# A change to a kernel

A Trainium2 kernel in Tile for eight cores. Each change is traced through the code before it is run; then its result is given, and at the end why.

## The inputs

From the reference program:

~~~python
kernel_name = 'mk_adj_preln_d4_adj_r2_753952'
~~~

The reference program's inputs, by name, type and shape, before any split over the cores:

~~~text
x: bfloat16 [1354, 256]
adj: bfloat16 [1354, 1354]
L0_gnn_Wq: bfloat16 [256, 256]
L0_gnn_bq: bfloat16 [256]
L0_gnn_Wk: bfloat16 [256, 256]
L0_gnn_bk: bfloat16 [256]
L0_gnn_Wv: bfloat16 [256, 256]
L0_gnn_bv: bfloat16 [256]
L1_gnn_W_sa: bfloat16 [256, 256]
L1_gnn_a_sa: bfloat16 [1, 512]
L1_gnn_W_gcnb: bfloat16 [256, 256]
L1_gnn_b_gcnb: bfloat16 [256]
L1_gnn_Wa: bfloat16 [1, 512]
L1_gnn_ba: bfloat16 [1]
L1_gnn_Wb: bfloat16 [1, 512]
L1_gnn_bb: bfloat16 [1]
L2_gnn_W: bfloat16 [256, 256]
L2_gnn_b: bfloat16 [256]
L3_gnn_W: bfloat16 [256, 256]
L3_gnn_U: bfloat16 [256, 256]
~~~

## The kernel

This version passes the check below.

~~~python
import numpy as np
import ml_dtypes
import concourse.bass as bass
from concourse import mybir
BF = mybir.dt.bfloat16
F32 = mybir.dt.float32
AF = mybir.ActivationFunctionType
OP = mybir.AluOpType
AX = mybir.AxisListType
N, D, NC = 1354, 256, 8
Q = 170
NT = (96, 74)
WT = (96, 80)
NCH = (6, 5)
C0 = (0, 6)
C = 11
BIG = 1.0e30
VW = 258
BANKS = ((0, 3), (3, 3), (6, 3), (9, 2))
SBANKS = ((0, 3), (3, 3), (6, 2), (8, 2), (10, 1))
TBANKS = (((0, 5), (5, 5), (10, 1)), ((0, 6), (6, 5)))
ALL = [list(range(NC))]
def input_shard_spec():
    return {}
def _slot_tables():
    pad = np.zeros((128, C), np.float32)
    p = np.arange(128)
    r, a = p // 16, p % 16
    for c in range(5):
        l = 96 + 5 * a + c
        pad[(l >= Q) | (r * Q + l >= N), 6 + c] = -BIG
    own = np.zeros((240, C, Q), np.float32)
    for i in range(Q):
        a_i, c_i = (i // 6, i % 6) if i < 96 else ((i - 96) // 5, 6 + (i - 96) % 5)
        own[112 + a_i, c_i, i] = 1.0
    bf = ml_dtypes.bfloat16
    return pad.astype(bf), own.astype(bf)
def kernel(tc, ins, outs):
    with tc.manual_schedule():
        _body(tc, ins, outs)
def _body(tc, ins, outs):
    nc = tc.nc
    out = outs[0]
    pe, dve, act, pool, sp = nc.tensor, nc.vector, nc.scalar, nc.gpsimd, nc.sync
    pad_np, own_np = _slot_tables()
    pad_d = nc.inline_tensor(pad_np, name="padtab")
    own_d = nc.inline_tensor(own_np, name="owntab")
    pid = sp.partition_id()
    why = "partition_id is 0..7"
    def within(v, lo, hi):
        return nc.s_assert_within(v, lo, hi, skip_runtime_bounds_check_because=why)
    row0 = sp.snap(pid * Q)
    row1 = sp.snap(pid * Q + 96)
    row2 = within(sp.snap(pid * Q + 164 - (pid // 7) * 6), 164, 1348)
    with tc.sbuf_pool(name="sb", bufs=1) as sb, tc.psum_pool(name="ps", bufs=1) as ps:
        def S(shape, dt, name):
            return sb.tile(shape, dt, name=name)
        def bank(name, dt=F32):
            return ps.tile([128, 512 if dt == F32 else 1024], dt, name=name, tag="st", bufs=5)
        def small(name, dt=F32):
            return ps.tile([128, 512 if dt == F32 else 1024], dt, name=name, tag="sm", bufs=3)
        xt = S([96, 2, D], BF, "xt")
        sp.dma_start(out=xt[0:96, 0, :], in_=ins["x"][bass.ds(row0, 96), :])
        sp.dma_start(out=xt[0:68, 1, :], in_=ins["x"][bass.ds(row1, 68), :])
        sp.dma_start(out=xt[68:74, 1, :], in_=ins["x"][bass.ds(row2, 6), :])
        W = {}
        def wtile(nm):
            W[nm] = S([128, 2, D], BF, nm + "_s")
        def loadw(nm, eng):
            if nm not in W:
                wtile(nm)
            eng.dma_start(out=W[nm][:], in_=ins[nm][:, :].rearrange("(k p) f -> p k f", p=128))
        def loadr(nm, n, eng):
            W[nm] = S([1, n], BF, nm + "_s")
            src = ins[nm]
            src = src[:].unsqueeze(0) if len(src.shape) == 1 else src[:, :]
            eng.dma_start(out=W[nm][:], in_=src)
        loadw("L0_gnn_Wq", act)
        loadw("L0_gnn_Wk", act)
        bqc = S([128, 2], BF, "bqc")
        act.dma_start(out=bqc[:], in_=ins["L0_gnn_bq"][:].rearrange("(k p) -> p k", p=128))
        warm_src = S([128, 512], BF, "warm_src")
        dve.memset(warm_src[:], 0.0)
        warm_act = S([1, 2], F32, "warm_act")
        act.activation(warm_act[:, 0:1], warm_src[0:1, 0:1], AF.Exp)
        def warm(n, cols=512):
            w = small("warm")
            for _ in range(n):
                pe.matmul(w[:, 0:cols], warm_src[:, 0:128], warm_src[:, 0:cols], start=True, stop=True)
        loadw("L0_gnn_Wv", act)
        ident = S([128, 128], BF, "ident")
        onesb = S([128, 176], BF, "onesb")
        mhalf = S([128, 2], F32, "mhalf")
        pool.memset(onesb[:], 1.0)
        pool.affine_select(ident[:], onesb[:, 0:128], pattern=[[-1, 128]], compare_op=OP.is_equal,
                           fill=0.0, base=0, channel_multiplier=1)
        pool.memset(mhalf[:], -0.5)
        onesf = S([1, 1], F32, "onesf")
        pool.memset(onesf[:], 1.0)
        ident2 = S([128, 128], BF, "ident2")
        dve.tensor_scalar(ident2[:], ident[:], 2.0, None, OP.mult)
        adjn = S([96, 2, NC * Q], BF, "adjn")
        pool.memset(adjn[:, :, N:NC * Q], 0.0)
        adj = ins["adj"]
        sp.dma_start(out=adjn[0:96, 0, 0:N], in_=adj[bass.ds(row0, 96), :])
        sp.dma_start(out=adjn[0:68, 1, 0:N], in_=adj[bass.ds(row1, 68), :])
        sp.dma_start(out=adjn[68:74, 1, 0:N], in_=adj[bass.ds(row2, 6), :])
        padc = S([128, C], BF, "padc")
        sp.dma_start(out=padc[:], in_=pad_d[:, :])
        loadw("L1_gnn_W_sa", sp)
        loadw("L2_gnn_W", sp)
        bvb = S([96, D], BF, "bvb")
        sp.dma_start(out=bvb[:], in_=ins["L0_gnn_bv"][:].unsqueeze(0).to_broadcast([96, D]))
        wcol = S([128, 3, 4], BF, "wcol")
        loadr("L1_gnn_ba", 1, sp)
        loadr("L1_gnn_bb", 1, sp)
        hn = [S([96, 2, D], BF, f"hn{i}") for i in range(4)]
        yn = S([96, 2, D], BF, "yn")
        ht = {i: S([128, 2, 176], BF, f"ht{i}") for i in (0, 1, 3)}
        gh = [[S([128, NCH[t], VW if i in (0, 3) else D], BF, f"gh{i}{t}") for t in range(2)] for i in range(4)]
        vn = {i: S([96, 2, D], BF, f"vn{i}") for i in (0, 3)}
        gt0 = [S([128, 2, NC, WT[t]], BF, f"gta{t}") for t in range(2)]
        gt3 = [S([128, 2, NC, WT[t]], BF, f"gtd{t}") for t in range(2)]
        go = [S([NT[t], NC, D], BF, f"go{t}") for t in range(2)]
        vn1 = S([96, 2, VW], BF, "vn1")
        gv1 = [S([128, NCH[t], VW], BF, f"gv1{t}") for t in range(2)]
        srn = S([96, 2], F32, "srn")
        gsr = [S([128, NCH[t], 1], F32, f"gsr{t}") for t in range(2)]
        er = S([96, 2], F32, "er")
        rs2 = S([96, 2], F32, "rs2")
        gr2 = [S([128, NCH[t], 1], F32, f"gr2{t}") for t in range(2)]
        dr = S([96, 2], F32, "dr")
        adjb = [S([96, 2, NC, WT[t]], BF, f"adjb{t}") for t in range(2)]
        pool.memset(ht[0][:, :, Q:176], 0.0)
        for t in range(2):
            pool.memset(adjb[1][:, t, :, 74:80], 0.0)
        pool.memset(hn[0][64:96, 1, :], 0.0)
        pool.memset(vn[0][64:96, 1, :], 0.0)
        for t in range(2):
            pool.memset(gh[0][t][:, :, D:VW], 1.0)
        warm(6)
        shared = [g[:, :, 0:D] for gg in gh for g in gg] + [g[:] for g in gt0 + gt3 + go] + [g[:] for g in gv1 + gsr + gr2]
        with tc.collective(replica_groups=ALL, sems=16, shared_outs=shared) as cc:
            sem = list(cc.sems)
            nsem = [0]
            def send(dst, src, pattern, acquire, **sizes):
                s = sem[nsem[0]]
                nsem[0] += 1
                kw = {"sizes": sizes} if sizes else {}
                inc = cc.remote_dma_broadcast_einops(dst, src, remote_sem=s, repeat=pattern, **kw)
                return (s, inc, acquire)
            def send_all(calls):
                s = sem[nsem[0]]
                total, acquires = 0, []
                for f in calls:
                    i0 = nsem[0]
                    _, inc, acq = f()
                    nsem[0] = i0
                    total += inc
                    acquires += acq
                nsem[0] += 1
                return [(s, total, acquires)]
            def arrive(*tokens):
                for s, inc, acquire in tokens:
                    cc.wait_inc(s, inc, acquire=acquire)
            def send_rows(g, h, t):
                w = WT[t]
                return send(g[t][:, :, 0:D], h[0:w, t, :], "R (a c) f -> S (R a) c f", [g[t][:, :, 0:D]], a=16, c=NCH[t])
            def send_t(g, h, t):
                return send(g[t][:], h[:, :, t * 96:t * 96 + WT[t]], "R p k f -> S p k R f", [g[t][:]])
            def key_t(g, k, c):
                t = 0 if c < 6 else 1
                return g[t][:, k].rearrange("p r f -> p (r f)")[:, c - C0[t]::NCH[t]]
            def key_n(g, c):
                t = 0 if c < 6 else 1
                return g[t][:, c - C0[t]]
            ln = {}
            def layernorm(i, src, pre, post, mid=None):
                st, mv, ve, rs, xc = [], [], [], [], []
                ln[i] = (xc, rs)
                for t in range(2):
                    st.append(S([96, 6], F32, f"st{i}{t}"))
                    mv.append(S([96, 2], F32, f"mv{i}{t}"))
                    ve.append(S([96, 1], F32, f"ve{i}{t}"))
                    rs.append(S([96, 1], F32, f"rs{i}{t}"))
                    xc.append(S([96, D], F32, f"xc{i}{t}"))
                def stats(t):
                    dve.bn_stats(st[t][0:NT[t]], src[0:NT[t], t, :])
                def rstd(t):
                    n = NT[t]
                    dve.bn_aggr(mv[t][0:n], st[t][0:n])
                    dve.tensor_scalar(ve[t][0:n], mv[t][0:n, 1:2], 1e-5, None, OP.add)
                    pool.tensor_tensor(rs[t][0:n], ve[t][0:n], mhalf[0:n, 0:1], OP.pow)
                def center(t):
                    n = NT[t]
                    dve.tensor_scalar(xc[t][0:n], src[0:n, t, :], mv[t][0:n, 0:1], 0.0, OP.subtract, OP.max)
                pre(0)
                stats(0)
                rstd(0)
                center(0)
                pre(1)
                stats(1)
                act.mul(hn[i][0:96, 0, :], xc[0][:], rs[0][:])
                send0 = post(0)
                rstd(1)
                if send0:
                    send0()
                center(1)
                if mid:
                    mid()
                dve.tensor_scalar(hn[i][0:74, 1, :], xc[1][0:74], rs[1][0:74], None, OP.mult)
                send1 = post(1)
                if send1:
                    send1()
            def transpose_own(i, t, eng):
                n = NT[t]
                pt = small(f"pt{i}{t}", BF)
                v = pt[:, 0:192].rearrange("p (k f) -> p k f", k=2)
                for k in range(2):
                    pe.transpose(v[:, k, 0:n], hn[i][0:n, t, k * 128:k * 128 + 128], ident[0:n, 0:n])
                dst = ht[i][:, :, t * 96:t * 96 + n]
                if eng is act:
                    act.copy(dst, v[:, :, 0:n])
                else:
                    dve.tensor_copy(dst, v[:, :, 0:n])
            def col_of(row_ap, n, p, off):
                for j in range(n):
                    pe.matmul(p[:, off + j:off + j + 1], row_ap[:, j * 128:(j + 1) * 128], onesb[0:1, 0:1],
                              start=True, stop=True, skip_group_check=True)
            def transpose_w(w, dst, tag, late=False):
                p = small(tag, BF)
                v = p[:, 0:512].rearrange("p (k f) -> p k f", k=2)
                for dk in range(2):
                    for ek in range(2):
                        pe.transpose(v[:, dk, ek * 128:ek * 128 + 128], w[:, ek, dk * 128:dk * 128 + 128], ident[:])
                if late:
                    return lambda: act.copy(dst[:], v)
                act.copy(dst[:], v)
            def matw(lw, rw, dst, scale, tag):
                p = bank(tag)
                v = p[:].rearrange("p (k f) -> p k f", k=2)
                for dk in range(2):
                    for ek in range(2):
                        pe.matmul(v[:, dk, :], lw[:, ek, dk * 128:dk * 128 + 128], rw[:, ek, :],
                                  start=(dk == 0 and ek == 0), stop=(dk == 1 and ek == 1), skip_group_check=True)
                act.mul(dst[:], v, scale)
            def queries(m, hT, t, tag, eng, bias=None):
                n = NT[t]
                p = small(f"{tag}p{t}")
                v = p[:, 0:2 * n].rearrange("p (k f) -> p k f", k=2)
                g = S([128, 2, n], BF, f"{tag}{t}")
                for mk in range(2):
                    for k in range(2):
                        pe.matmul(v[:, mk, :], m[:, k, mk * 128:mk * 128 + 128], hT[:, k, t * 96:t * 96 + n],
                                  start=(mk == 0 and k == 0), stop=(k == 1), skip_group_check=True)
                if bias is None:
                    (act.copy if eng is act else dve.tensor_copy)(g[:], v)
                else:
                    for mk in range(2):
                        if eng is act:
                            act.activation(g[:, mk, :], v[:, mk, :], AF.Identity, bias=bias[:, mk:mk + 1])
                        else:
                            dve.tensor_scalar(g[:, mk, :], v[:, mk, :], bias[:, mk:mk + 1], None, OP.add)
                return g
            def values(i, w, t, p):
                n = NT[t]
                for k in range(2):
                    pe.matmul(p[0:n, t * D:t * D + D], ht[i][:, k, t * 96:t * 96 + n], w[:, k, :],
                              start=(t == 0 and k == 0), stop=(k == 1), skip_group_check=True)
            def values_out(i, t, p, eng):
                n = NT[t]
                (act.copy if eng is act else dve.tensor_copy)(vn[i][0:n, t, :], p[0:n, t * D:t * D + D])
            Wq, Wk = W["L0_gnn_Wq"], W["L0_gnn_Wk"]
            m0 = S([128, 2, D], BF, "m0")
            matw(Wq, Wk, m0, 1.0 / 16.0, "m0p")
            wvT = S([128, 2, D], BF, "wvT")
            c0 = S([128, 2], F32, "c0")
            e_t0, e_h1, e_h2, e_t3 = [], [], [], []
            adjt = S([128, C, Q], BF, "adjt")
            def adj_blocks(t):
                n = NT[t]
                v = adjn[0:n, t, :].rearrange("p (r f) -> p r f", r=NC)
                dve.tensor_copy(adjb[0][0:n, t], v[:, :, 0:96])
                dve.tensor_copy(adjb[1][0:n, t, :, 0:74], v[:, :, 96:Q])
            adjp = [bank(f"adjp{b}", BF) for b in range(4)]
            def adj_tr(b, t):
                c_, nch = BANKS[b]
                n = NT[t]
                for j in range(nch):
                    kt = 0 if c_ + j < 6 else 1
                    src = adjb[kt][0:n, t].rearrange("p r f -> p (r f)")[:, c_ + j - C0[kt]::NCH[kt]]
                    pe.transpose(adjp[b][:, j * Q + t * 96:j * Q + t * 96 + n], src, ident[0:n, 0:n])
            def adj_evac(b, eng):
                c_, nch = BANKS[b]
                d = adjt[:, c_:c_ + nch, :]
                s = adjp[b][:, 0:nch * Q].rearrange("p (c f) -> p c f", f=Q)
                (act.copy if eng is act else dve.tensor_copy)(d, s)
            c0p = small("c0p")
            def post0(t):
                transpose_own(0, t, act)
                if t == 0:
                    wv_out()
                    for m in range(2):
                        for k in range(2):
                            pe.matmul(c0p[:, m:m + 1], Wk[:, k, m * 128:m * 128 + 128], bqc[:, k:k + 1],
                                      start=(m == 0 and k == 0), stop=(m == 1 and k == 1), skip_group_check=True)
                    warm(1)
                else:
                    adj_tr(2, 0)
                    adj_tr(3, 0)
                return lambda: e_t0.append(send_t(gt0, ht[0], t))
            def mid0():
                adj_blocks(0)
                adj_tr(0, 0)
                adj_tr(1, 0)
                warm(1, 256)
            wv_out = transpose_w(W["L0_gnn_Wv"], wvT, "wvp", True)
            warm(2)
            layernorm(0, xt, lambda t: None, post0, mid0)
            adj_blocks(1)
            act.mul(c0[:], c0p[:, 0:2], 1.0 / 16.0)
            adj_tr(0, 1)
            adj_tr(1, 1)
            adj_evac(0, dve)
            adj_evac(1, act)
            g0 = [queries(m0, ht[0], 0, "g0", dve, c0)]
            adj_tr(2, 1)
            adj_tr(3, 1)
            adj_evac(2, dve)
            adj_evac(3, act)
            g0.append(queries(m0, ht[0], 1, "g0", act, c0))
            vp0 = small("vp0")
            for t in range(2):
                values(0, wvT, t, vp0)
            for t in range(2):
                values_out(0, t, vp0, act)
            e_h0 = send_all([lambda t=t: send_rows(gh[0], vn[0], t) for t in range(2)])
            late = ("L1_gnn_W_gcnb", "L3_gnn_W", "L3_gnn_U")
            for nm in late:
                wtile(nm)
                pool.memset(W[nm][:, 0, 0:1], 0.0)
            adjc = S([128, 11, 176], BF, "adjc")
            pool.memset(adjc[:, :, 0:6], 0.0)
            pool.memset(adjc[:, :, 170:176], 1.0)
            pool.memset(adjc[:, 10, :], 0.0)
            ownt = S([128, C, Q], BF, "ownt")
            pool.memset(ownt[:, 0, 0:1], 0.0)
            pool.memset(wcol[:, :, 0:1], 0.0)
            for j, nm in enumerate(("L1_gnn_a_sa", "L1_gnn_Wa", "L1_gnn_Wb")):
                sp.dma_start(out=wcol[:, j, :], in_=ins[nm][:, :].rearrange("o (j p) -> p (o j)", p=128))
            for nm in late:
                loadw(nm, sp)
            loadr("L1_gnn_b_gcnb", D, sp)
            loadr("L2_gnn_b", D, sp)
            sp.dma_start(out=ownt[:], in_=own_d[bass.ds(within(sp.snap(112 - pid * 16), 0, 112), 128), :, :])
            o7 = sp.snap((pid // 7) * 6)
            dst0 = within(sp.snap(6 - o7), 0, 6)
            colv = adj[:, bass.ds(within(sp.snap(row0 - o7), 0, 1184), Q)]
            sp.dma_start(out=adjc[:, 0:10, bass.ds(dst0, Q)],
                         in_=colv[0:1280, :].rearrange("(c p) i -> p c i", p=128))
            sp.dma_start(out=adjc[0:74, 10, bass.ds(dst0, Q)], in_=colv[1280:1354, :])
            for h in (hn[1], hn[2], vn[3]):
                pool.memset(h[64:96, 1, :], 0.0)
            pool.memset(yn[64:96, 1, :], 0.0)
            pool.memset(ht[3][:, :, Q:176], 0.0)
            pool.memset(vn1[64:96, 1, :], 0.0)
            pool.memset(vn1[:, :, D + 1:VW], 0.0)
            pool.memset(srn[:], 0.0)
            pool.memset(rs2[:], 0.0)
            xb = S([96, 2, D], F32, "xb")
            for t in range(2):
                pool.tensor_tensor(xb[0:NT[t], t, :], bvb[0:NT[t], :], xt[0:NT[t], t, :], OP.add)
            def view(tile, t, nch):
                return tile[:, 0:nch * NT[t]].rearrange("p (c f) -> p c f", f=NT[t])
            def open_bank(tag, t, b, lhs, rhs, pads=False):
                c_, nch = TBANKS[t][b]
                n = NT[t]
                st = bank(f"{tag}{t}{b}")
                v = view(st, t, nch)
                pads = pads and c_ + nch > 6
                if pads:
                    pe.matmul(v, ident[:], padc[:, c_:c_ + nch].unsqueeze(2).to_broadcast([128, nch, n]),
                              start=True, stop=False, skip_group_check=True)
                pe.matmul(v, lhs[:], rhs[:, c_:c_ + nch, t * 96:t * 96 + n], start=not pads, stop=False, skip_group_check=True)
                return v
            def softmax(i, s, g, gt):
                pm = [S([128, 2, NT[t]], BF, f"pm{i}{t}") for t in range(2)]
                nm = [S([NT[t], 1], BF, f"nm{i}{t}") for t in range(2)]
                et = [S([128, C, NT[t]], BF, f"et{i}{t}") for t in range(2)]
                def dots(t, b, j0=0, j1=9):
                    c_, nch = TBANKS[t][b]
                    for j in range(j0, min(j1, nch)):
                        for k in range(2):
                            pe.matmul(s[t][b][:, j, :], key_t(gt, k, c_ + j), g[t][:, k, :],
                                      start=False, stop=(j == nch - 1 and k == 1), skip_group_check=True)
                def top(t, b):
                    dve.tensor_reduce(pm[t][:, b, :], s[t][b].rearrange("p c f -> p f c"), AX.X, OP.max)
                def fold():
                    dve.tensor_tensor(pm[0][:, 0, :], s[0][2][:, 0, :], pm[0][:, 0, :], OP.max)
                def flip(t, between=None):
                    p = small(f"mt{i}{t}", BF)
                    for b in range(2):
                        if b and between:
                            between()
                        pe.transpose(p[0:NT[t], b * 128:b * 128 + 128], pm[t][:, b, :], ident[:])
                    return p
                def neg(t, p):
                    dve.tensor_reduce(nm[t][:], p[0:NT[t], 0:256], AX.X, OP.max, negate=True)
                def sub(t, order=range(3)):
                    n = NT[t]
                    for b in order[:len(TBANKS[t])]:
                        nch = TBANKS[t][b][1]
                        pe.matmul(s[t][b], nm[t][:].to_broadcast([n, 128]),
                                  ident[0:n, 0:n].unsqueeze(1).to_broadcast([n, nch, n]),
                                  start=False, stop=True, skip_group_check=True)
                def exp(t, steps=None):
                    for b, j, nch in steps or [(b, 0, nch) for b, (_, nch) in enumerate(TBANKS[t])]:
                        c_ = TBANKS[t][b][0] + j
                        act.activation(et[t][:, c_:c_ + nch, :], s[t][b][:, j:j + nch, :], AF.Exp)
                return et, dots, top, fold, flip, neg, sub, exp
            def rowsum(tag, et, t):
                p = small(tag)
                for c in range(C):
                    pe.matmul(p[0:NT[t], 0:1], et[:, c, :], onesb[:, 0:1], start=(c == 0), stop=(c == C - 1), skip_group_check=True)
                return p
            def gather(p, g, w, chunks, n, q0=0):
                v = p[:, 0:2 * n].rearrange("p (k f) -> p k f", k=2)
                for c in chunks:
                    for k in range(2):
                        pe.matmul(v[:, k, :], key_n(g, c)[:, k * 128:k * 128 + 128], w[:, c, q0:q0 + n],
                                  start=(c == 0 and k == 0), stop=(c == C - 1), skip_group_check=True)
                return v
            def evac(v, n, name, eng):
                u = S([128, 2, n], BF, name)
                (act.copy if eng is act else dve.tensor_copy)(u[:], v)
                return u
            def attend(p, et, g, t, width, chunks=range(C), first=True, last=True):
                n = NT[t]
                for c in chunks:
                    pe.matmul(p[0:n, 0:width], et[t][:, c, :], key_n(g, c)[:, 0:width],
                              start=(c == chunks[0] and first), stop=(c == chunks[-1] and last), skip_group_check=True)
            def attend_t(tag, p, et, g, den, eng):
                n = NT[1]
                v = gather(small(f"{tag}p"), g, et[1], range(C), n)
                dp = rowsum(f"{tag}d", den[1], 1)
                u = evac(v, n, tag, eng)
                for k in range(2):
                    pe.matmul(p[0:n, k * 128:k * 128 + 128], u[:, k, :], ident[:], start=(k == 0), stop=(k == 1), skip_group_check=True)
                return dp[0:n, 0:1]
            def project(p, u, w, t, start=True):
                n = NT[t]
                for k in range(2):
                    pe.matmul(p[0:n, 0:D], u[:, k, :], w[:, k, :], start=(start and k == 0), stop=(k == 1), skip_group_check=True)
            def open0(t, b):
                s0[t][b] = open_bank("s0", t, b, ident2, adjt, True)
            s0 = [[None] * 3, [None] * 2]
            wsT = S([128, 2, D], BF, "wsT")
            whl = S([128, 2, 2], BF, "whl")
            wrb = S([96, D], F32, "wrb")
            at = S([128, C, Q], BF, "at")
            m1 = S([128, C, Q], BF, "m1")
            gb_r = S([1, 2], BF, "gb_r")
            wg = S([128, 4, 3], BF, "wg")
            x1 = S([96, 2, D], F32, "x1")
            rd0 = S([96, 2], F32, "rd0")
            open0(0, 0)
            et0, dots, top, fold, flip, neg, sub, exp = softmax(0, s0, g0, gt0)
            arrive(e_t0[0])
            dots(0, 0)
            top(0, 0)
            open0(0, 2)
            open0(0, 1)
            arrive(e_t0[1])
            dots(0, 2)
            fold()
            dots(0, 1)
            top(0, 1)
            open0(1, 0)
            open0(1, 1)
            dots(1, 0, 0, 3)
            f0 = flip(0)
            neg(0, f0)
            dots(1, 0, 3)
            top(1, 0)
            dots(1, 1)
            top(1, 1)
            sub(0, (2, 0, 1))
            exp(0, ((2, 0, 1), (0, 0, 2), (0, 2, 3), (1, 0, 5)))
            o0 = [bank("o00"), None]
            arrive(*e_h0)
            attend(o0[0], et0, gh[0], 0, D + 1, (10,), last=False)
            f1 = flip(1, lambda: attend(o0[0], et0, gh[0], 0, D + 1, (0,), first=False, last=False))
            neg(1, f1)
            ws_out = transpose_w(W["L1_gnn_W_sa"], wsT, "wsp", True)
            dve.tensor_scalar(at[:], adjt[:], 0.0, None, OP.not_equal)
            dve.tensor_scalar(m1[:], adjt[:], 0.0, BIG, OP.is_equal, OP.mult)
            attend(o0[0], et0, gh[0], 0, D + 1, range(1, 5), first=False, last=False)
            sub(1)
            exp(1)
            ws_out()
            attend(o0[0], et0, gh[0], 0, D + 1, range(5, 10), first=False)
            o0[1] = bank("o01")
            den0 = [o0[0][0:96, D:D + 1], None]
            u0v = gather(small("u01p"), gh[0], et0[1], range(C), 74)
            u0 = evac(u0v, 74, "u01", act)
            wp = small("wlrp")
            for k in range(2):
                pe.matmul(wp[0:96, 0:D], wcol[:, 0, 2 + k:3 + k].to_broadcast([128, 96]), wsT[:, k, :],
                          start=(k == 0), stop=(k == 1), skip_group_check=True)
            act.mul(wrb[:], wp[0:96, 0:D], -0.99)
            dp0 = rowsum("u01d", et0[1], 1)
            for m in range(2):
                for k in range(2):
                    pe.matmul(dp0[:, 8 + m:9 + m], wsT[:, k, m * 128:m * 128 + 128], wcol[:, 0, k:k + 1],
                              start=False, stop=(k == 1), skip_group_check=True)
            for k in range(2):
                pe.matmul(o0[1][0:74, k * 128:k * 128 + 128], u0[:, k, :], ident[:], start=(k == 0), stop=(k == 1), skip_group_check=True)
            den0[1] = dp0[0:74, 0:1]
            act.mul(whl[:, 0, :], dp0[:, 8:10], 0.99)
            act.copy(gb_r[:, 0:1], W["L1_gnn_ba"][:])
            act.copy(gb_r[:, 1:2], W["L1_gnn_bb"][:])
            act.copy(wg[:, :, 0:2], wcol[:, 1:3, :].rearrange("p w j -> p j w"))
            act.copy(wg[:, 2:4, 2], whl[:, 0, :])
            def pre1(t):
                n = NT[t]
                dve.reciprocal(rd0[0:n, t:t + 1], den0[t])
                if t == 1:
                    dot_r(0)
                dve.scalar_tensor_tensor(x1[0:n, t, :], o0[t][0:n, 0:D], rd0[0:n, t:t + 1], xb[0:n, t, :], OP.mult, OP.add)
            def key_score(t):
                n = NT[t]
                dve.tensor_tensor(srn[0:n, t:t + 1], dr[0:n, t:t + 1], ln[1][1][t][0:n], OP.mult)
            def scaled_values(t):
                n = NT[t]
                act.activation(er[0:96, t:t + 1], srn[0:96, t:t + 1], AF.Exp, scale=1.0 / 99.0)
                p = small(f"vp1{t}")
                for k in range(2):
                    pe.matmul(p[0:n, 0:D], ht[1][:, k, t * 96:t * 96 + n], W["L1_gnn_W_sa"][:, k, :], start=(k == 0), stop=(k == 1))
                act.mul(vn1[0:n, t, 0:D], p[0:n, 0:D], er[0:n, t:t + 1])
            def post1(t):
                if t == 0:
                    dve.scalar_tensor_tensor(whl[:, 1, :], dp0[:, 8:10], 0.99, whl[:, 0, :], OP.mult, OP.subtract)
                    act.copy(cnt[0:1, 0, 0:Q], cnt_p[0:1, 0:Q])
                    e_h1.append(send_rows(gh[1], hn[1], t))
                    transpose_own(1, t, act)
                    open_b()
                    slope(0)
            slb = bank("slb")
            def slope(t):
                n = NT[t]
                for hl in range(2):
                    for k in range(2):
                        pe.matmul(slb[:, t * 96:t * 96 + n], whl[:, hl, k:k + 1].to_broadcast([128, 128]), ht[1][:, k, t * 96:t * 96 + n],
                                  start=(hl == 0 and k == 0), stop=(hl == 1 and k == 1), skip_group_check=True)
            dot_s = S([96, D], F32, "dot_s")
            def dot_r(t):
                n = NT[t]
                dve.scalar_tensor_tensor(dot_s[0:n, :], ln[1][0][t][0:n], 1.0, wrb[0:n, :], OP.mult, OP.mult, accum_out=dr[0:n, t:t + 1])
            cnt_p = small("cntp")
            for c in range(C):
                pe.matmul(cnt_p[0:1, 0:Q], onesb[:, 0:1], at[:, c, :], start=(c == 0), stop=(c == C - 1), skip_group_check=True)
            cnt = S([1, 2, 176], F32, "cnt")
            pool.memset(cnt[:], 1.0)
            b2f = S([1, D], F32, "b2f")
            pool.tensor_copy(b2f[:], W["L2_gnn_b"][:])
            pbb = bank("pb")
            pb = [pbb[:, 0:D], pbb[:, D:2 * D]]
            def open_b():
                for t in range(2):
                    n = NT[t]
                    pe.matmul(pb[t][0:n, :], onesb[0:1, 0:n], W["L1_gnn_b_gcnb"][:, :], start=(t == 0), stop=False, skip_group_check=True)
            e_s = []
            ac = S([128, 11, 176], BF, "ac")
            def ac_part(a, b):
                dve.tensor_scalar(ac[:, a:b, :], adjc[:, a:b, :], 0.0, None, OP.not_equal)
            def mid1():
                key_score(0)
                scaled_values(0)
                dot_r(1)
                key_score(1)
                e_s.extend(send_all([lambda t=t: send(gsr[t][:], srn[0:WT[t], t:t + 1], "R (a c) f -> S (R a) c f", [gsr[t][:]], a=16, c=NCH[t])
                                     for t in range(2)]))
            layernorm(1, x1, pre1, post1, mid1)
            e_h1.append(send_rows(gh[1], hn[1], 1))
            tt_p = bank("ttp")
            arrive(e_h1[0])
            gather(tt_p, gh[1], adjt, range(0, 1), Q)
            ac_part(0, 6)
            transpose_own(1, 1, dve)
            ac_part(6, 11)
            gather(tt_p, gh[1], adjt, range(1, 3), Q)
            slope(1)
            scaled_values(1)
            pool.tensor_copy(vn1[:, :, D], er[:])
            e_v1 = [send(gv1[t][:], vn1[0:WT[t], t, :], "R (a c) f -> S (R a) c f", [gv1[t][:]], a=16, c=NCH[t]) for t in range(2)]
            x1h = S([96, 2, D], F32, "x1h")
            for t in range(2):
                n = NT[t]
                pool.tensor_scalar(x1h[0:n, t, :], x1[0:n, t, :], 0.5, None, OP.add)
            gather(tt_p, gh[1], adjt, range(3, 6), Q)
            arrive(e_h1[1])
            ttv = gather(tt_p, gh[1], adjt, range(6, C), Q)
            wk = S([128, C, Q], F32, "wk")
            et1 = S([128, C, Q], BF, "et1")
            def span(x, t, b):
                c_, nch = TBANKS[t][b]
                return x[t][:, c_:c_ + nch, :]
            arrive(*e_s)
            pa = [bank("pa0"), bank("pa1")]
            def attend1(t, chunks):
                n = NT[t]
                for c in chunks:
                    pe.matmul(pa[t][0:n, 0:D + 1], et1[:, c, t * 96:t * 96 + n], key_n(gv1, c)[:, 0:D + 1],
                              start=(c == 0), stop=(c == C - 1), skip_group_check=True)
            def branch_b(t):
                n = NT[t]
                for k in range(2):
                    pe.matmul(pb[t][0:n, :], tt[:, k, t * 96:t * 96 + n], W["L1_gnn_W_gcnb"][:, k, :],
                              start=False, stop=(k == 1), skip_group_check=True)
            def scores1(b):
                c_, nch = SBANKS[b]
                for c in range(c_, c_ + nch):
                    kt = 0 if c < 6 else 1
                    dve.scalar_tensor_tensor(wk[:, c, :], slb[:, 0:Q], gsr[kt][:, c - C0[kt], :], m1[:, c, :], OP.subtract, OP.max)
            s3 = S([128, C, Q], BF, "s3")
            def s3_bank(b):
                c_, nch = BANKS[b]
                dve.tensor_tensor(s3[:, c_:c_ + nch, :], ownt[:, c_:c_ + nch, :], adjt[:, c_:c_ + nch, :], OP.add)
            def exp1(b):
                c_, nch = SBANKS[b]
                act.activation(et1[:, c_:c_ + nch, :], wk[:, c_:c_ + nch, :], AF.Exp, scale=-1.0)
            def rank_one(t, chunks):
                n = NT[t]
                for c in chunks:
                    for k in range(2):
                        pe.matmul(u1v[:, k, :], key_n(gv1, c)[:, k * 128:k * 128 + 128], et1[:, c, 96:Q],
                                  start=(c == 0 and k == 0), stop=(c == C - 1), skip_group_check=True)
            gth = S([96, 4], F32, "gth")
            el = S([96, 2], F32, "el")
            gate_p = small("gatep")
            u1p = small("u1p")
            u1v = u1p[:, 0:148].rearrange("p (k f) -> p k f", k=2)
            yb = [S([96, D], F32, f"yb{t}") for t in range(2)]
            y1 = S([96, 2, D], F32, "y1")
            th = [S([96, D], F32, f"th{t}") for t in range(2)]
            x2 = S([96, 2, D], F32, "x2")
            ca = S([96, 2], F32, "ca")
            def gates_own(t):
                n = NT[t]
                for k in range(2):
                    pe.matmul(gate_p[0:n, t * 4:t * 4 + 3], ht[1][:, k, t * 96:t * 96 + n], wg[:, 2 + k, :],
                              start=(t == 0 and k == 0), stop=False, skip_group_check=True)
                pe.matmul(gate_p[0:n, t * 4:t * 4 + 2], onesb[0:1, 0:n], gb_r[:], start=False, stop=False, skip_group_check=True)
            def gates_sum(t):
                n = NT[t]
                for k in range(2):
                    pe.matmul(gate_p[0:n, t * 4:t * 4 + 2], tt[:, k, t * 96:t * 96 + n], wg[:, k, 0:2],
                              start=False, stop=(k == 1), skip_group_check=True)
            def y_b(t):
                n = NT[t]
                act.mul(yb[t][0:n, :], pb[t][0:n, :], gth[0:n, 2 * t + 1:2 * t + 2])
            def scale_a(t, den):
                n = NT[t]
                dve.tensor_scalar(ca[0:n, t:t + 1], den, el[0:n, t:t + 1], gth[0:n, 2 * t:2 * t + 1], OP.add, OP.mult)
                dve.reciprocal(ca[0:n, t:t + 1], ca[0:n, t:t + 1])
            def y_a(t):
                n = NT[t]
                dve.scalar_tensor_tensor(y1[0:n, t, :], pa[t][0:n, 0:D], ca[0:n, t:t + 1], yb[t][0:n, :], OP.mult, OP.add)
            def squash(t):
                n = NT[t]
                act.activation(th[t][0:n, :], y1[0:n, t, :], AF.Tanh, scale=0.5)
            scores1(0)
            scores1(1)
            scores1(2)
            for t in range(2):
                gates_own(t)
            exp1(0)
            tt = evac(ttv, Q, "tts", act)
            exp1(1)
            arrive(e_v1[0])
            attend1(0, range(0, 3))
            for t in range(2):
                gates_sum(t)
            branch_b(0)
            attend1(0, range(3, 6))
            exp1(2)
            scores1(3)
            exp1(3)
            scores1(4)
            exp1(4)
            for t in range(2):
                n = NT[t]
                dve.tensor_scalar(gth[0:n, 2 * t:2 * t + 1], gate_p[0:n, 4 * t:4 * t + 1], -60.0, None, OP.max)
            for t in range(2):
                n = NT[t]
                act.activation(gth[0:n, 2 * t + 1:2 * t + 2], gate_p[0:n, 4 * t + 1:4 * t + 2], AF.Tanh, scale=0.5)
                act.activation(el[0:n, t:t + 1], gate_p[0:n, 4 * t + 2:4 * t + 3], AF.Exp, scale=1.0 / 99.0)
                act.activation(gth[0:n, 2 * t:2 * t + 1], gth[0:n, 2 * t:2 * t + 1], AF.Exp, scale=-1.0)
            s3_bank(0)
            for t in range(2):
                n = NT[t]
                dve.tensor_scalar(gth[0:n, 2 * t + 1:2 * t + 2], gth[0:n, 2 * t + 1:2 * t + 2], 0.5, 0.5, OP.mult, OP.add)
                dve.tensor_scalar(el[0:n, t:t + 1], el[0:n, t:t + 1], 1e-5, None, OP.mult)
                dve.tensor_scalar(gth[0:n, 2 * t:2 * t + 1], gth[0:n, 2 * t:2 * t + 1], 1.0, None, OP.add)
            arrive(e_v1[1])
            attend1(0, range(6, 8))
            branch_b(1)
            y_b(0)
            attend1(0, range(8, C))
            rank_one(1, range(0, C))
            den1 = small("den1")
            for c in range(C):
                pe.matmul(den1[0:74, 0:1], et1[:, c, 96:Q], key_n(gv1, c)[:, D:D + 1], start=(c == 0), stop=(c == C - 1), skip_group_check=True)
            scale_a(0, pa[0][0:96, D:D + 1])
            y_a(0)
            y_b(1)
            u1 = evac(u1v, 74, "u1", act)
            squash(0)
            for k in range(2):
                pe.matmul(pa[1][0:74, k * 128:k * 128 + 128], u1[:, k, :], ident[:], start=(k == 0), stop=(k == 1), skip_group_check=True)
            scale_a(1, den1[0:74, 0:1])
            w3T = S([128, 2, D], BF, "w3T")
            warm(1)
            w3_out = transpose_w(W["L3_gnn_W"], w3T, "w3p", True)
            deg4 = small("deg4")
            for t in range(2):
                n = NT[t]
                for c in range(11):
                    pe.matmul(deg4[0:n, t:t + 1], ac[:, c, 6 + t * 96:6 + t * 96 + n], onesb[:, 0:1],
                              start=(t == 0 and c == 0), stop=(c == 10), skip_group_check=True)
            warm(5)
            st2, mv2, ve2 = [[S([96, w], F32, f"{nm}2{t}") for t in range(2)] for nm, w in (("st", 6), ("mv", 2), ("ve", 1))]
            def x2_of(t):
                n = NT[t]
                dve.scalar_tensor_tensor(x2[0:n, t, :], th[t][0:n, :], 0.5, x1h[0:n, t, :], OP.mult, OP.add)
            def stats2(t):
                dve.bn_stats(st2[t][0:NT[t]], x2[0:NT[t], t, :])
            def rows2(t):
                n, w = NT[t], WT[t]
                dve.bn_aggr(mv2[t][0:n], st2[t][0:n])
                dve.tensor_scalar(hn[2][0:n, t, :], x2[0:n, t, :], mv2[t][0:n, 0:1], 0.0, OP.subtract, OP.max)
                dve.tensor_scalar(ve2[t][0:n], mv2[t][0:n, 1:2], 1e-5, None, OP.add)
                def scales():
                    pool.tensor_tensor(rs2[0:n, t:t + 1], ve2[t][0:n], mhalf[0:n, 0:1], OP.pow)
                    return send(gr2[t][:], rs2[0:w, t:t + 1], "R (a c) f -> S (R a) c f", [gr2[t][:]], a=16, c=NCH[t])
                e_h2.extend(send_all([lambda: send_rows(gh[2], hn[2], t), scales]))
            x2_of(0)
            y_a(1)
            squash(1)
            w3_out()
            stats2(0)
            rows2(0)
            x2_of(1)
            stats2(1)
            rows2(1)
            t1T = S([128, 2, D], BF, "t1T")
            matw(W["L3_gnn_U"], w3T, t1T, 1.0, "t1p")
            o2 = [bank("o20"), bank("o21")]
            for t in range(2):
                pe.matmul(o2[t][0:NT[t], 0:D], cnt[0:1, 0, t * 96:t * 96 + NT[t]], b2f[:], start=True, stop=False, skip_group_check=True)
            warm(1, 256)
            rdeg = S([96, 2], F32, "rdeg")
            for t in range(2):
                dve.reciprocal(rdeg[0:NT[t], t:t + 1], deg4[0:NT[t], t:t + 1])
            s3_bank(1)
            u2p = [small("u2p0"), small("u2p1")]
            ats = S([128, C, Q], BF, "ats")
            u2v = [None, None]
            def scale_keys(c, eng):
                r = gr2[0 if c < 6 else 1][:, c - C0[0 if c < 6 else 1], :]
                if eng is act:
                    act.mul(ats[:, c, :], at[:, c, :], r)
                else:
                    dve.tensor_scalar(ats[:, c, :], at[:, c, :], r, None, OP.mult)
            def sum_keys(t, chunks):
                u2v[t] = gather(u2p[t], gh[2], ats, chunks, NT[t], t * 96)
            arrive(e_h2[0])
            for c in range(0, 6):
                scale_keys(c, act if c > 3 else dve)
                for t in range(2):
                    sum_keys(t, range(c, c + 1))
            arrive(e_h2[1])
            for c in range(6, C):
                scale_keys(c, act if c > 8 else dve)
                sum_keys(0, range(c, c + 1))
            sum_keys(1, range(6, C))
            for b in (2, 3):
                s3_bank(b)
            nb3 = S([128, C, Q], BF, "nb3")
            dve.tensor_scalar(nb3[:], s3[:], 0.0, -BIG, OP.is_le, OP.mult)
            u2 = [evac(u2v[0], 96, "u20", act), evac(u2v[1], 74, "u21", act)]
            for t in range(2):
                project(o2[t], u2[t], W["L2_gnn_W"], t, False)
            m3 = S([128, 2, D], BF, "m3")
            matw(t1T, w3T, m3, 1.0, "m3p")
            x3 = S([96, 2, D], F32, "x3")
            def pre3(t):
                n = NT[t]
                dve.scalar_tensor_tensor(x3[0:n, t, :], o2[t][0:n, 0:D], rdeg[0:n, t:t + 1], x2[0:n, t, :], OP.mult, OP.add)
            g3 = []
            def post3(t):
                transpose_own(3, t, act)
                if t == 0:
                    s3b[1].append(open_bank("s3", 1, 1, ident, nb3))
                    warm(1, 256)
                else:
                    warm(2, 256)
                g3.append(queries(m3, ht[3], t, "g3", act if t == 0 else dve))
                if t == 0:
                    warm(1)
                return lambda: e_t3.append(send_t(gt3, ht[3], t))
            s3b = [[open_bank("s3", 0, b, ident, nb3) for b in range(3)], [open_bank("s3", 1, 0, ident, nb3)]]
            warm(3)
            layernorm(3, x3, pre3, post3)
            vp3 = small("vp3")
            for t in range(2):
                values(3, W["L3_gnn_W"], t, vp3)
            for t in range(2):
                values_out(3, t, vp3, act)
            e_h3 = send_all([lambda t=t: send_rows(gh[3], vn[3], t) for t in range(2)])
            et3, dots, top, fold, flip, neg, sub, exp = softmax(3, s3b, g3, gt3)
            arrive(e_t3[0])
            dots(0, 0)
            top(0, 0)
            dots(1, 0)
            top(1, 0)
            arrive(e_t3[1])
            dots(0, 2)
            fold()
            dots(0, 1)
            top(0, 1)
            dots(1, 1)
            warm(1)
            f0 = flip(0)
            top(1, 1)
            neg(0, f0)
            warm(1)
            f1 = flip(1)
            neg(1, f1)
            warm(1)
            sub(0, (2, 0, 1))
            spans = (((10, 1), (0, 2), (2, 3), (5, 2), (7, 3)), ((0, 6), (6, 5)))
            def exps(t):
                for c_, nch in spans[t]:
                    b, off = (0, 0) if c_ < 5 or t == 1 and c_ < 6 else (2, 10) if t == 0 and c_ == 10 else (1, TBANKS[t][1][0])
                    act.activation(et3[t][:, c_:c_ + nch, :], s3b[t][b][:, c_ - off:c_ - off + nch, :], AF.Exp)
            exps(0)
            sub(1)
            es3 = [[S([128, nch, NT[t]], BF, f"es3{t}{b}") for b, (c_, nch) in enumerate(spans[t])] for t in range(2)]
            def weigh(t, b):
                c_, nch = spans[t][b]
                dve.tensor_tensor(es3[t][b][:], et3[t][:, c_:c_ + nch, :], s3[:, c_:c_ + nch, t * 96:t * 96 + NT[t]], OP.mult)
            arrive(*e_h3)
            rd3 = S([96, 2], F32, "rd3")
            o3 = [bank("o30"), bank("o31"), bank("o32")]
            den3 = small("den3")
            half = (S([128, 3, 96], BF, "half0"), S([128, 5, 74], BF, "half1"))
            def sum3(t, e, start=False, stop=False):
                pe.matmul(den3[0:NT[t], t:t + 1], e, onesb[:, 0:1], start=start, stop=stop, skip_group_check=True)
            def rden3(t):
                dve.reciprocal(rd3[0:NT[t], t:t + 1], den3[0:NT[t], t:t + 1])
            for b, (c_, nch) in enumerate(spans[0]):
                weigh(0, b)
                for c in ((10, 0, 1), (), (2, 3), (), ())[b]:
                    sum3(0, et3[0][:, c, :], start=(c == 10))
                if b == 4:
                    dve.tensor_tensor(half[0][:], et3[0][:, 4:7, :], et3[0][:, 7:10, :], OP.add)
                for j in range(nch):
                    c = c_ + j
                    if c == 8:
                        for i in range(3):
                            sum3(0, half[0][:, i, :], stop=(i == 2))
                    pe.matmul(o3[0][0:96, 0:D], es3[0][b][:, j, :], key_n(gh[3], c)[:, 0:D],
                              start=(c == 10), stop=(c == 9), skip_group_check=True)
            exps(1)
            u3p = [small("u3p0"), small("u3p1")]
            weigh(1, 0)
            weigh(1, 1)
            pool.tensor_tensor(half[1][:], et3[1][:, 0:5, :], et3[1][:, 5:10, :], OP.add)
            rden3(0)
            for k in range(2):
                for b, (c_, nch) in enumerate(spans[1]):
                    for j in range(nch):
                        c = c_ + j
                        pe.matmul(u3p[k][:, 0:74], key_n(gh[3], c)[:, k * 128:k * 128 + 128], es3[1][b][:, j, :],
                                  start=(c == 0), stop=(c == C - 1), skip_group_check=True)
            sum3(1, et3[1][:, 10, :])
            for c in range(5):
                sum3(1, half[1][:, c, :], stop=(c == 4))
            u3 = [S([128, 74], BF, f"u3{k}") for k in range(2)]
            for k in range(2):
                act.copy(u3[k][:], u3p[k][:, 0:74])
            for k in range(2):
                pe.matmul(o3[1 + k][0:74, 0:128], u3[k][:], ident[:], start=True, stop=True)
            dve.scalar_tensor_tensor(yn[0:96, 0, :], o3[0][0:96, 0:D], rd3[0:96, 0:1], x3[0:96, 0, :], OP.mult, OP.add)
            e_y = [send(go[0][:], yn[0:96, 0, :], "R p f -> S p R f", [go[0][:]])]
            rden3(1)
            for k in range(2):
                at_k = slice(k * 128, k * 128 + 128)
                dve.scalar_tensor_tensor(yn[0:74, 1, at_k], o3[1 + k][0:74, 0:128], rd3[0:74, 1:2], x3[0:74, 1, at_k], OP.mult, OP.add)
            e_y.append(send(go[1][:], yn[0:74, 1, :], "R p f -> S p R f", [go[1][:]]))
            lo, hi = 0, 96
            for t in range(2):
                arrive(e_y[t])
                sp.dma_start(out=out[0:1190, :].rearrange("(r l) f -> l r f", l=Q)[lo:hi], in_=go[t][:, 0:7, :])
                last = 96 if t == 0 else 68
                act.dma_start(out=out[1190 + lo:1190 + lo + last, :], in_=go[t][0:last, 7, :])
                lo, hi = 96, Q
~~~

## The check

Each version is built for the chip and then run in the instruction-level simulator with its race detector on. The run must end, and the outputs must be finite and agree with the reference within bounds. A version can fail by a data race, a semaphore race, a deadlock, NaN or inf, wrong values, a read of memory that it has not written, or a refusal by the build. The simulator fills memory that was never written with NaN and refuses most reads of bytes that still belong to an earlier tile. Tile gives a tile its slot at its first write; tiles of one tag take their slots in the order in which the code first writes them, while other ready work may be reordered; a deadlock over slots is found when the kernel is built.

## Change 1, to the kernel above

~~~diff
--- before.py
+++ after.py
@@ -344,7 +344,6 @@
             pool.memset(adjc[:, :, 170:176], 1.0)
             pool.memset(adjc[:, 10, :], 0.0)
             ownt = S([128, C, Q], BF, "ownt")
-            pool.memset(ownt[:, 0, 0:1], 0.0)
             pool.memset(wcol[:, :, 0:1], 0.0)
             for j, nm in enumerate(("L1_gnn_a_sa", "L1_gnn_Wa", "L1_gnn_Wb")):
                 sp.dma_start(out=wcol[:, j, :], in_=ins[nm][:, :].rearrange("o (j p) -> p (o j)", p=128))
@@ -352,7 +351,6 @@
                 loadw(nm, sp)
             loadr("L1_gnn_b_gcnb", D, sp)
             loadr("L2_gnn_b", D, sp)
-            sp.dma_start(out=ownt[:], in_=own_d[bass.ds(within(sp.snap(112 - pid * 16), 0, 112), 128), :, :])
             o7 = sp.snap((pid // 7) * 6)
             dst0 = within(sp.snap(6 - o7), 0, 6)
             colv = adj[:, bass.ds(within(sp.snap(row0 - o7), 0, 1184), Q)]
@@ -597,6 +595,8 @@
             for t in range(2):
                 n = NT[t]
                 pool.tensor_scalar(x1h[0:n, t, :], x1[0:n, t, :], 0.5, None, OP.add)
+            pool.tensor_copy(ownt[0:96, 0, 0:1], x1h[0:96, 1, 0:1])
+            sp.dma_start(out=ownt[:], in_=own_d[bass.ds(within(sp.snap(112 - pid * 16), 0, 112), 128), :, :])
             gather(tt_p, gh[1], adjt, range(3, 6), Q)
             arrive(e_h1[1])
             ttv = gather(tt_p, gh[1], adjt, range(6, C), Q)
@@ -696,7 +696,6 @@
                 act.activation(gth[0:n, 2 * t + 1:2 * t + 2], gate_p[0:n, 4 * t + 1:4 * t + 2], AF.Tanh, scale=0.5)
                 act.activation(el[0:n, t:t + 1], gate_p[0:n, 4 * t + 2:4 * t + 3], AF.Exp, scale=1.0 / 99.0)
                 act.activation(gth[0:n, 2 * t:2 * t + 1], gth[0:n, 2 * t:2 * t + 1], AF.Exp, scale=-1.0)
-            s3_bank(0)
             for t in range(2):
                 n = NT[t]
                 dve.tensor_scalar(gth[0:n, 2 * t + 1:2 * t + 2], gth[0:n, 2 * t + 1:2 * t + 2], 0.5, 0.5, OP.mult, OP.add)
@@ -779,6 +778,7 @@
                 scale_keys(c, act if c > 3 else dve)
                 for t in range(2):
                     sum_keys(t, range(c, c + 1))
+            s3_bank(0)
             arrive(e_h2[1])
             for c in range(6, C):
                 scale_keys(c, act if c > 8 else dve)
~~~

### Trace

1. The diff, hunk by hunk.
   - Hunk 1 removes `pool.memset(ownt[:, 0, 0:1], 0.0)`, which was the first write of `ownt` (bf16, [128, 11, 170]).
   - Hunk 2 removes the `sp` load of `ownt` from `own_d`.
   - Hunk 3 adds, after the `x1h` loop, `pool.tensor_copy(ownt[0:96, 0, 0:1], x1h[0:96, 1, 0:1])` and re-adds the same load.
   - Hunk 4 removes `s3_bank(0)` from between the gate activations and the gate arithmetic.
   - Hunk 5 adds `s3_bank(0)` between the six-chunk loop of `scale_keys` and `arrive(e_h2[1])`.
   - No PSUM bank, pool tag or collective semaphore is added.

2. Hunks 1 and 2: does any reader of `ownt` come between the old and new positions of the load? The only reader is `s3_bank`, whose line is `dve.tensor_tensor(s3[:, c_:c_ + nch, :], ownt[...], adjt[...], OP.add)`. All four of its calls come after the new load. The load writes `ownt[:]` from 128 rows starting at `112 - pid * 16`: start 112 for pid 0, 64 for pid 3, 0 for pid 7. The table has 240 rows, so 112 + 128 = 240 is the extreme and is in bounds. Every element of `ownt` is therefore written by the DMA before any use.

3. Slot of `ownt`: its first write is now the GpSimd copy. It is a tile of its own name in a `bufs=1` pool, so it shares its slot with no other tile. The size is unchanged.

4. Hunk 3, legality of the copy. Both operands are in SBUF, both start at partition 0, and each gives 96 partitions by one element. The fp32 to bf16 conversion is done by a compute engine, not by a DMA. GpSimd may use SBUF, so engine and memory are legal.

5. Hunk 3, which bytes are read? The source is `x1h[0:96, 1, 0:1]`: partitions 0 to 95, index 1 of the middle dimension, column 0. The writer is `pool.tensor_scalar(x1h[0:n, t, :], x1[0:n, t, :], 0.5, None, OP.add)` with `n = NT[t]` and `NT = (96, 74)`.
   - Trip t = 0 writes partitions 0..95 of half 0.
   - Trip t = 1 writes partitions 0..73 of half 1.
   - Partitions 74..95 of half 1 receive nothing from either trip.

6. Could another line fill partitions 74..95 of `x1h`? The tile is made by `x1h = S([96, 2, D], F32, "x1h")` just above the loop. The memsets of rows 64..96 cover `hn[0]`, `vn[0]`, `hn[1]`, `hn[2]`, `vn[3]`, `yn` and `vn1`; `x1h` is not in any of them. Its one other use is in `x2_of`, which reads `x1h[0:n, t, :]` and stays inside the 74 rows. So 22 elements of the source are never written by any instruction, on every core and every schedule.

7. Does the later overwrite by the DMA make this harmless? It replaces the 22 bad elements in `ownt`, so no value from them would reach `s3`. The read itself still takes place first, on memory that still holds the simulator's NaN fill, and the check names a read of unwritten memory as a failure.

8. Ordering of the new pair: the DMA overwrites bytes that the copy wrote, a write after write from `pool` to `sp`, and Tile tracks such dependencies and makes the semaphores. The `sp` queue then waits on `x1h`, which depends on `x1`, which depends on the layer 0 attention. Nothing that feeds those is a later `sp` load: the `adjc`, `wcol` and weight loads are all issued before. No cycle appears.

9. Hunks 4 and 5: `s3_bank(0)` writes `s3[:, 0:3, :]`. The readers are `nb3`, built after banks 2 and 3, and `weigh`, later still. Bank 0 now comes after bank 1 in code order, and the ranges 0..2 and 3..5 are disjoint. It is VectorE work with SBUF operands starting in the same quadrant, and its position before `arrive(e_h2[1])` holds no wait that a peer needs first, since both `rows2` sends were issued earlier. The gate arithmetic that followed the old call does not read `s3`.

10. Weighing: the moved load and the moved `s3_bank(0)` trace clean. The one fault is the 96-row read of a half that has 74 written rows. It is certain and met on the first run of the added copy, before the DMA could hide it. The forecast is a refusal over a read of never-written memory; a NaN report is the nearer alternative, since the copied value would itself be NaN.

Verdict before the run: it reads memory that it has not written, or goes out of bounds (chance of passing: 4 in 100).

### Result

The version read memory that it had not written, or went out of bounds.

~~~text
concourse.bass_interp.WorkerFailure: Worker process crashed during simulation: 1 (exit code 1), 5 (exit code 1), 6 (exit code 1)
Worker 1 raised RuntimeError: Attempt to read data for sbuf tensor x1h_627 (id: 117) accessed memory that's partially uninitialized
(The other workers' errors are in this exception's `raised`, and on stderr.)
~~~

## Trying a fix

Steps 5 and 6 already found this fault. The message names `x1h_627` as partially uninitialized: the added `pool.tensor_copy` reads 96 partitions of half 1, of which `NT[1] = 74` are written. One repair is to keep the copy's dependence on `x1h` within those 74 rows.

~~~diff
--- before.py
+++ after.py
@@ -596,5 +596,5 @@
                 n = NT[t]
                 pool.tensor_scalar(x1h[0:n, t, :], x1[0:n, t, :], 0.5, None, OP.add)
-            pool.tensor_copy(ownt[0:96, 0, 0:1], x1h[0:96, 1, 0:1])
+            pool.tensor_copy(ownt[0:74, 0, 0:1], x1h[0:74, 1, 0:1])
             sp.dma_start(out=ownt[:], in_=own_d[bass.ds(within(sp.snap(112 - pid * 16), 0, 112), 128), :, :])
             gather(tt_p, gh[1], adjt, range(3, 6), Q)
~~~

The copy now reads exactly rows that the t = 1 trip of the `x1h` loop writes, and its destination rows are all overwritten by the load, which still waits for it. No tile, bank or semaphore is added. The remaining risk is a second fault behind the first, in the late load on `sp` or the moved `s3_bank(0)`; both trace clean, since all readers of `ownt` and `s3` come afterwards. Chance of passing: 93 in 100.

The patched version passed the check.

The run confirms that with `0:74` on both operands the kernel passes with the moved load and the moved `s3_bank(0)` in place; neither move was tested alone, and the patched version was not run on a chip. The patch cures the fault: the unwritten rows are no longer read. It gives up nothing of the change, since the load still waits for half 1. Reading `x1h[0:96, 0, 0:1]` would also stay within written rows, but the copy's data dependence would then be on half 0 only.

## Why change 1 failed

The check's own statement covers the case: a `pool.tensor_copy` that reads memory that the kernel has not written fails, even when a later write replaces what was copied. Before the change, `ownt` was first written by a memset, which reads nothing, and `x2_of` reads `x1h` only on `0:n`.

By the code a chip would not be harmed, since the load overwrites the stray values before `s3_bank` reads them.

The trace in hindsight. The forecast was right. Step 5 decided it, by running both trips of the `x1h` loop, and step 6 closed the way out by listing the memsets that leave `x1h` untouched. The counts in steps 2 and 6 hold. The refusal came at the read itself, which settles step 10's alternative of a NaN report. The patched version keeps the moved load and the moved `s3_bank(0)`, so its pass agrees with steps 2, 8 and 9. No second fault showed.

To carry over. When a read is added, even one meant only to order a later load, compare the bytes it reads with the bytes its producers write, since a tile of 96 partitions may have only 74 filled.
